# A change to a kernel

A Trainium2 kernel in raw Bass. Each change is traced through the code before it is run; then its result is given, and at the end why.

## The inputs

From the reference program:

~~~python
kernel_name = 'mk_gnn_ffn_d1_gnn_r16_a141a8'
~~~

The reference program's inputs, by name, type and shape:

~~~text
x: float32 [625, 512]
src: int32 [20000]
dst: int32 [20000]
edge_attr_512: float32 [20000, 512]
L0_gnn_path_coeffs: float32 [64]
L0_gnn_path_indices: int32 [64, 3]
L0_ffn_Wr: float32 [512, 64]
L0_ffn_sWg: float32 [2, 512, 512]
L0_ffn_sWu: float32 [2, 512, 512]
L0_ffn_sWd: float32 [2, 512, 512]
L0_ffn_Wg: float32 [64, 512, 512]
L0_ffn_Wu: float32 [64, 512, 512]
L0_ffn_Wd: float32 [64, 512, 512]
~~~

## The kernel

This version passes the check below. Parts that the changes do not touch are left out, as marked.

~~~python
import concourse.bass as bass
from concourse import mybir
ALU = mybir.AluOpType
ACT = mybir.ActivationFunctionType
AX = mybir.AxisListType
F32 = mybir.dt.float32
I32 = mybir.dt.int32
U32 = mybir.dt.uint32
RMAX = bass.bass_isa.ReduceOp.max
ds = bass.ds
def gnn_moe(nc, x, src, dst, edge_attr, path_coeffs, path_indices, w_router,
            s_gate, s_up, s_down, w_gate, w_up, w_down, out):
    sync, act, pool, pe, dve = nc.sync, nc.scalar, nc.gpsimd, nc.tensor, nc.vector
    N, D = x.shape
    NE_EDGES = src.shape[0]
    NP_PATHS = path_coeffs.shape[0]
    EXT = 32
    NSEG = D // EXT
    E = w_router.shape[1]
    F = w_gate.shape[2]
    TOPK = 6
    EPS = 1e-5
    P = 128
    BP = 125
    NB = N // BP
    KT = D // P
    FT = F // P
    QW = 4
    CW = 4
    EC = QW * CW
    GE = P * EC
    QE = GE // QW
    NG = -(-NE_EDGES // GE)
    NR = NG * QW
    SHORT = NE_EDGES - (NG - 1) * GE
    FQ, REST = divmod(SHORT, QE)
    EC0 = CW * FQ + 1
    WIN = P // QW
    MAXJ = (N - 1) // WIN
    PPQ = P // EXT
    NFT = NP_PATHS // PPQ
    PARTS = 4
    PP = NP_PATHS // PARTS
    HP = PP // 2
    SUB = 2 * PARTS
    FPP = NFT // PARTS
    TA, TC = 64, 32
    TB = TA + TC
    UG = EXT // FPP
    CAP = -(-N // TB) * TB
    MAXB = CAP // TB
    KA = 5
    YR = 8
    OFF = 8192
    LOW, HIGH = -3e38, 3e38
    MAXC = -(-(E + N * TOPK // TB) // 4) * 4
    TCR = MAXC + 4
    assert UG * PP == P and UG * NSEG == P
    NPAIR = N * TOPK
    LPP = -(-(E * CAP + TB) // P)
    assert s_gate.shape[0] == 2
    assert N == NB * BP and TCR <= P
    assert FQ == QW - 1 and 0 < REST <= P and NG % 2 == 0 and NR <= P
    def sb(name, shape, dt=F32):
        return nc.alloc_sbuf_tensor(name, shape, dt)
    ident = sb("ident", [P, P])
    X = sb("X", [BP, NB, D])
    WSZ = 2 * KT * F + FT * D
    GSZ = EC * D
    PSZ = EC * HP * EXT
    R_H = 4 * WSZ
    R_HT = R_H + NB * D
    R_HID = R_HT + KT * N
    R_N = R_HID + 2 * FT * BP
    R_PR = 4 * GSZ
    BIG = R_PR + 2 * PSZ
    big = sb("big", [P, BIG])
    xs, es = [[big[:, k * GSZ:(k + 1) * GSZ].rearrange("p (c d) -> p c d", c=EC) for k in ks]
              for ks in ((0, 2), (1, 3))]
    pr = [big[:, R_PR + k * PSZ:R_PR + (k + 1) * PSZ].rearrange("p (c d) -> p c d", c=EC) for k in (0, 1)]
    ring = big[:, 0:4 * WSZ]
    def weights_in(mem, o):
        gu = mem[:, o:o + 2 * KT * F].rearrange("p (w k f) -> p w k f", w=2, k=KT)
        d = mem[:, o + 2 * KT * F:o + WSZ].rearrange("p (j d) -> p j d", j=FT)
        return gu, d
    def weights(slot):
        return weights_in(ring, slot * WSZ)
# ... lines 88 to 90 left out
    H = hmem[0:BP, :].rearrange("p (b d) -> p b d", b=NB)
# ... lines 92 to 95 left out
    O_EV = 2 * EC * WIN
    O_PL = O_EV + 3 * D
    O_HID = NB * TOPK * E
# ... lines 99 to 107 left out
    at = [WSZ]
    def later(parts, size, dt=F32):
        o = at[0]
        at[0] += size
        assert at[0] <= BIG - R_N
        v = nodes[0:parts, o:o + size]
        return v if dt is F32 else v.bitcast(dt)
# ... lines 115 to 122 left out
    def for_lists(parts, size):
        o = at_list[0]
        at_list[0] += size
        assert at_list[0] <= R_N
        return big[0:parts, o:o + size]
# ... lines 128 to 131 left out
    rank6 = for_lists(BP, NB * TOPK).rearrange("p (b k) -> p b k", b=NB)
    desf = for_lists(BP, NB * TOPK)
    desf3 = desf.rearrange("p (b k) -> p b k", b=NB)
    cb = sb("cb", [P, E, MAXB - 1])[:, :, :]
    cnt = sb("cnt", [P, E])
    cs_ = [sb(f"cs{k}", [P, E])[:, :] for k in range(6)]
    dst_f = sb("dst_f", [P, NR * CW])
    dst_f3 = dst_f[:, :].rearrange("p (g r) -> p g r", r=CW)
    idx = sb("idx", [P, NR * CW], I32)
    idxx = sb("idxx", [P, EC], I32)
    wdst = sb("wdst", [P, NR * CW])
    nrow = sb("nrow", [P, NG])
    wdx = sb("wdx", [P, EC])
    nrx = sb("nrx", [P, 1])
    woff = sb("woff", [P, MAXJ + 1])
    iotaw = sb("iotaw", [P, N])
    opening = sb("opening", [P, 3 * SUB])
    rowv = sb("rowv", [NR, 4])
    wmax = sb("wmax", [P, 2])
    steps = sb("steps", [P, MAXJ])
    gtab = sb("gtab", [1, NG], I32)
    ntab = sb("ntab", [1, 1], I32)
    offs = sb("offs", [1, 2 * NP_PATHS], I32)
    praw = sb("praw", [1, 3 * NP_PATHS], I32)
    at_tmp = [R_PR + NB * D]
    def until_products(parts, size, dt=F32):
        o = at_tmp[0]
        at_tmp[0] += size
        assert at_tmp[0] <= BIG
        v = big[0:parts, o:o + size]
        return v if dt is F32 else v.bitcast(dt)
    segm, segi, mski = until_products(P, P), until_products(P, P, I32), until_products(P, P, I32)
    dst_r, src_r = until_products(NR, QE, I32), until_products(NR, QE, I32)
    dst_q, src_q, low_q = until_products(NR, QE), until_products(NR, QE), until_products(NR, QE)
    diag = until_products(NR, 2 * NR)
    quarter, quart_i = until_products(NR, P), until_products(NR, P, I32)
    ofgroup, lo_of = until_products(NR, NG), until_products(NR, NG)
    lane_i, lane = until_products(P, 1, I32), until_products(P, 1)
    fill = until_products(P, LPP * 4, I32).rearrange("p (r c) -> p r c", c=4)
    xn = big[0:BP, R_PR:R_PR + NB * D].rearrange("p (b d) -> p b d", b=NB)
# ... lines 172 to 183 left out
    idx8 = later(BP, NB * 8, U32).rearrange("p (b k) -> p b k", b=NB)
    e8 = later(BP, NB * 8).rearrange("p (b k) -> p b k", b=NB)
    pay = sb("pay", [BP, NB * TOPK, 4], I32)
    vals = sb("vals", [BP, NB, 1 + 2 * TOPK])
    rep8 = sb("rep8", [BP, NB, 8])
    rkm = sb("rkm", [BP, NB, KA])
    codes = sb("codes", [BP, NB, TOPK])
    one1 = sb("one1", [BP, NB * TB])
    oneh = [m.rearrange("p (b r) -> p b r", b=NB)
            for m in (one1[:, :], sel[0:BP, :, :].rearrange("p q u -> p (q u)")[:, 0:NB * TB])]
    mr = one1[:, 0:NB * (E + 2)].rearrange("p (b e) -> p b e", b=NB)
    idx_1 = sb("idx_1", [TB, E], I32)
    gs = sb("gs", [P, 2, E])
    halfm = sb("halfm", [P, 2])
    lin = sb("lin", [BP, 2, NB])
    desi = sb("desi", [BP, NB * TOPK], I32)
    ctab = sb("ctab", [P, 4], I32)
    crow = sb("crow", [1, TCR * 4], I32)
    Lg = sb("Lg", [TB, MAXC - E, 4], I32)
    Ls = sb("Ls", [P, 2, MAXC - E, 4], I32)
    none = [sb(f"none{k}", [2, 4], I32) for k in range(4)]
    gi = [sb(f"gi{k}", [TB, 1], I32) for k in range(4)]
    si = [sb(f"si{k}", [P, 2], I32) for k in range(4)]
    half = sb("half", [P, 2])
    sia = sb("sia", [P, 2, E], I32)
    mrow = sb("mrow", [1, E + 1], I32)
    yall = ring[:, 0:NB * TOPK * D].rearrange("p (b k d) -> p b k d", b=NB, k=TOPK)
    ps = nc.alloc_psum_tensor("ps", [P, 8 * 512], F32)
    def bank(k, n=512):
        return ps[:, 512 * k:512 * k + n]
    xn_d = nc.dram_tensor("xn_d", [N, D], F32).ap()
    h_d = nc.dram_tensor("h_d", [N, D], F32).ap()
    pair_d = nc.dram_tensor("pair_d", [P * LPP, 4], I32).ap()
    y_d = nc.dram_tensor("y_d", [(N + P - BP) * YR, D], F32).ap()
    ct_d = nc.dram_tensor("ct_d", [TCR, 4], I32).ap()
    def sem(name):
        return nc.alloc_semaphore(name)
    def at(t, *of):
        return isinstance(t, int) and t in of
    class Count:
        def __init__(self, eng, name):
            self.eng, self.sem, self.n = eng, sem(name), 0
        def __call__(self, ins):
            self.n += 1
            ins.then_inc(self.sem, 1)
            return self.n
        def own(self):
            self.eng.wait_ge(self.sem, self.n)
    V, A, G, T = Count(dve, "dve_n"), Count(act, "act_n"), Count(pool, "pool_n"), Count(pe, "pe_n")
    def VV(ins):
        V(ins)
        V.own()
    def after(eng, c, n=None):
        eng.wait_ge(c.sem, c.n if n is None else n)
    ticks, pe_ticks = sem("pool_ticks"), sem("pe_ticks")
    def pool_ready():
        pool.sem_inc(ticks, 1)
    def pe_ready():
        pe.sem_inc(pe_ticks, 1)
    def load(eng, name, *pairs, strided=False):
        s = sem(name)
        for o, i in pairs:
            eng.dma_start(o, i, allow_slow_non_contiguous=strided).then_inc(s, 16)
        return s, 16 * len(pairs)
    def rows(pairs_of):
        cut = BP // 16 * 16
        return [pairs_of(slice(0, cut)), pairs_of(slice(cut, BP))]
    e_in = [sem(f"e_in{k}") for k in (0, 1)]
    x_in = [sem(f"x_in{k}") for k in (0, 1)]
    part_ok = sem("part_ok")
    part_used = sem("part_used")
    def load_edges(s, first, until=None, quarters=range(QW), short=False):
        for h in quarters:
            if until is not None:
                sync.wait_ge(part_ok, until + 2 * h)
            if short and h == FQ:
                sync.dma_start(es[s][0:REST, CW * FQ, :], edge_attr[FQ * QE:SHORT, :]).then_inc(e_in[s], 16)
            else:
                sync.dma_start(es[s][:, CW * h:CW * (h + 1), :].rearrange("p r d -> p (r d)"),
                               edge_attr[ds(first + QE * h, QE), :].rearrange("(p r) d -> p (r d)", r=CW)
                               ).then_inc(e_in[s], 16)
    PER = 3
    def gather_sources(s, table, c0, until=None, chunks=EC):
        for c in range(chunks):
            if until is not None and c % PER == 0 and (c > 0 or not at(until, 0)):
                pool.wait_ge(part_used, until + c // PER)
            pool.indirect_dma_start(xs[s][:, c, :], None, xn_d[:, :],
                                    bass.IndirectOffsetOnAxis(ap=table[:, c0 + c:c0 + c + 1], axis=0)
                                    ).then_inc(x_in[s], 16)
    BA_ = 3
    def load_x(name, b0, b1):
        return load(sync, name, *rows(lambda r: (X[r, b0:b1, :], x.rearrange("(b p) d -> p b d", p=BP)[r, b0:b1])))
# ... lines 276 to 281 left out
    G(pool.affine_select(out=ident[:, :], in_=ident[:, :], compare_op=ALU.not_equal, fill=1.0,
                         base=0, pattern=[[-1, P]], channel_multiplier=1))
    G(pool.affine_select(out=tri[:, :], in_=ones[:, :], compare_op=ALU.is_gt, fill=0.0,
                         base=0, pattern=[[1, P]], channel_multiplier=-1))
    G(pool.iota(iotaw[:, :], pattern=[[1, N]], base=0, channel_multiplier=0,
                allow_small_or_imprecise_dtypes=True))
    G(pool.iota(woff[:, :], pattern=[[WIN, MAXJ + 1]], base=0, channel_multiplier=0,
                allow_small_or_imprecise_dtypes=True))
    G(pool.iota(steps[:, :], pattern=[[WIN, MAXJ]], base=WIN, channel_multiplier=0,
                allow_small_or_imprecise_dtypes=True))
    G(pool.iota(gtab[:, :], pattern=[[GE, NG]], base=SHORT - GE, channel_multiplier=0))
    G(pool.memset(es[0][:, CW * FQ, :], 0.0))
    g_rest = G.n
    G(pool.iota(lane_i[:, :], pattern=[[1, 1]], base=0, channel_multiplier=1))
    G(pool.iota(quart_i[:, :], pattern=[[0, P]], base=0, channel_multiplier=1))
    G(pool.iota(quarter[:, :], pattern=[[1, QW], [0, WIN]], base=0, channel_multiplier=0,
                allow_small_or_imprecise_dtypes=True))
    G(pool.affine_select(out=lo_of[:, :], in_=ones[0:NR, 0:NG], compare_op=ALU.is_ge, fill=0.0,
                         base=0, pattern=[[-QW, NG]], channel_multiplier=1))
    G(pool.iota(ioe[:, :], pattern=[[1, E]], base=0, channel_multiplier=0,
# ... lines 302 to 321 left out
    G(pool.affine_select(out=ofgroup[:, :], in_=lo_of[:, :], compare_op=ALU.is_ge, fill=0.0,
                         base=QW - 1, pattern=[[QW, NG]], channel_multiplier=-1))
    G(pool.memset(fill[:, :, 0:2], 1 << 20))
    g_const = G.n
    def by_lane(r):
        return r[FQ:QW, :].rearrange("g (p r) -> g p r", r=CW)[:, 0:REST, 0]
    V(dve.memset(dst_r[0:QW, :], -1))
    after(act, V)
    act.wait_ge(G.sem, g_src)
    def load_ends(name, r, ends):
        return load(act, name,
                    (r[QW:NR, :], ends[SHORT:NE_EDGES].rearrange("(g e) -> g e", e=QE)),
                    (r[0:FQ, :], ends[0:FQ * QE].rearrange("(g e) -> g e", e=QE)),
                    (by_lane(r), ends[FQ * QE:SHORT].rearrange("(g e) -> g e", g=1)), strided=True)
    s_src, n_src = load_ends("ld_src", src_r, src)
    s_dst, n_dst = load_ends("ld_dst", dst_r, dst)
    s_pi, n_pi = load(act, "ld_paths", (praw[:, :], path_indices.rearrange("(a n) c -> a (n c)", a=1)))
    cview = path_coeffs.rearrange("(t q) -> q t", q=PP)
    iview = path_indices.rearrange("(t q) c -> q t c", q=PP)
    pairs = []
    for qq in range(PARTS):
        pairs.append((cof[:, qq:qq + 1], cview[:, qq:qq + 1].unsqueeze(0).broadcast_to([UG, PP, 1])))
        pairs.append((i3i[:, qq:qq + 1], iview[:, qq, 2:3].unsqueeze(0).broadcast_to([UG, PP, 1])))
    s_co, n_co = load(sync, "ld_coef", *pairs, strided=True)
    act.wait_ge(G.sem, 3)
# ... lines 347 to 370 left out
    def store_rows(eng, name, b0, b1):
        return load(eng, name, *rows(lambda r: (xn_d.rearrange("(b p) d -> p b d", p=BP)[r, b0:b1], xn[r, b0:b1])))
    def x_there(b):
        if b in (0, BA_):
            dve.wait_ge(*(x_last if b else x_first))
# ... lines 376 to 380 left out
    sync.wait_ge(G.sem, g_rest)
    load_edges(0, 0, quarters=range(1, QW), short=True)
    act.wait_ge(s_xa, n_xa)
    s_wr, n_wr = load(act, "ld_router", (wr[:, :, :], w_router.rearrange("(p k) e -> p k e", k=KT)))
    act.wait_ge(G.sem, g_const)
    s_zero, n_zero = load(act, "fill_rows", (y_d[N * YR:, :], es[0][TC:TC + (P - BP) * YR, CW * FQ, :]))
    s_fill, n_fill = load(act, "fill_pairs", (pair_d.rearrange("(p r) c -> p r c", r=LPP), fill[:, :, :]))
    after(dve, G, g_const)
    dve.wait_ge(s_src, n_src)
# ... lines 390 to 394 left out
        ins = pe.transpose(bank(0)[:, NR * r:NR * (r + 1)],
                           src_q.rearrange("g (p r) -> g r p", r=CW)[:, r, :], ident[0:NR, 0:NR])
# ... lines 397 to 407 left out
    V(dve.tensor_reduce(lo, low_q, axis=AX.X, op=ALU.min))
# ... lines 409 to 431 left out
    v_win = V.n
    VV(dve.tensor_reduce(wmax[:, 0:1], bank(2)[:, NR:2 * NR], axis=AX.X, op=ALU.max))
    VV(dve.tensor_scalar(steps[:, :], steps[:, :], wmax[:, 0:1], None, ALU.is_le))
    VV(dve.tensor_reduce(wmax[:, 1:2], steps[:, :], axis=AX.X, op=ALU.add))
    VV(dve.tensor_copy(ntab[:, :], wmax[0:1, 1:2]))
    dve.wait_ge(s_pi, n_pi)
    VV(dve.tensor_scalar(offs[:, :].rearrange("p (n c) -> p n c", c=2),
                         praw[:, :].rearrange("p (n c) -> p n c", c=3)[:, :, 0:2], float(EXT), None, ALU.mult))
    v_tab = V.n
    dve.wait_ge(s_co, n_co)
    VV(dve.tensor_single_scalar(mski[:, :], segi[:, :], 2 * P - PP, op=ALU.bitwise_and))
    VV(dve.scalar_tensor_tensor(segm[:, :], mski[:, :], float(P), segm[:, :], ALU.is_equal, ALU.mult))
    VV(dve.tensor_scalar(i3f[:, :], i3i[:, :], 1.0, None, ALU.add))
    for qq in range(PARTS):
        V(dve.tensor_scalar(sel[:, qq, :], segm[:, :], i3f[:, qq:qq + 1], cof[:, qq:qq + 1],
                            ALU.is_equal, ALU.mult))
# ... lines 448 to 455 left out
    v_sel = V.n
    def rows_stored(eng):
        eng.wait_ge(s_xa, n_xa)
        eng.wait_ge(s_xb, n_xb)
    sync.wait_ge(x_in[0], 16 * EC0)
    sync.wait_ge(s_zero, n_zero)
    load_edges(1, SHORT)
    after(pool, V, v_idx)
    rows_stored(pool)
    gather_sources(0, idx, 0, chunks=EC0)
# ... lines 466 to 470 left out
    ev_ok, tp_ok, evt_ok, sel_ok, sum_ok = (sem(n) for n in ("ev_ok", "tp_ok", "evt_ok", "sel_ok", "sum_ok"))
# ... lines 472 to 474 left out
    BA, BS, BM = 0, 2, 3
    def edge_bank(qq):
        return bank(BA + qq % 2)
    def one_hots(t, s, bias, c0=0, c1=EC, chunks=EC):
        if c0 == 0 and not at(t, 0, 1):
            act.wait_ge(part_used, SUB * t - SUB)
        for c in range(c0, min(c1, chunks)):
            ins = act.activation(onehot[s][:, c, :], iotaw[:, 0:WIN], ACT.Abs, bias=bias(c))
        if c1 < chunks:
            return
        ins.then_inc(oh_ab, 1)
        act.wait_ge(oh_ab, t + 1)
        act.activation(onehot[s][:, 0:chunks, :], onehot[s][:, 0:chunks, :], ACT.Relu, scale=-1.0,
                       bias=ones[:, 0:1]).then_inc(oh_ok, 1)
    def place_rows(t, bias):
        if not at(t, 0):
            act.wait_ge(put_ok, NB * t)
        act.activation(place, iotaw[:, :], ACT.Abs, bias=bias).then_inc(pl_ab, 1)
        act.wait_ge(pl_ab, t + 1)
        act.activation(place, place, ACT.Relu, scale=-1.0, bias=ones[:, 0:1]).then_inc(place_ok, 1)
    def products(t, s, edges, sources, chunks=EC):
        for k in range(SUB):
            rg = regs[k % 2]
            dve.load(rg, offs[0:1, 2 * HP * k:2 * HP * (k + 1)])
            if k == 0:
                dve.wait_ge(e_in[s], edges)
                dve.wait_ge(x_in[s], sources)
            if k > 1 or not at(t, 0):
                dve.wait_ge(part_used, SUB * t + k - 1)
            for p in range(HP):
                o1 = dve.snap(rg[2 * p], min_val=0, max_val=D - EXT)
                o2 = dve.snap(rg[2 * p + 1], min_val=0, max_val=D - EXT)
                ins = dve.tensor_tensor(pr[k % 2][:, 0:chunks, EXT * p:EXT * (p + 1)],
                                        xs[s][:, 0:chunks, ds(o1, EXT)], es[s][:, 0:chunks, ds(o2, EXT)], ALU.mult)
                if p == HP - 1:
                    ins.then_inc(part_ok, 1)
                if k <= EC // PER and (p % PER == PER - 1 or p == HP - 1):
                    dve.memset(opening[:, PER * k + p // PER:PER * k + p // PER + 1], 0.0)
    def contract(t, s, k, chunks=EC):
        h0 = HP * EXT * (k % 2)
        pe.wait_ge(part_ok, SUB * t + k + 1)
        if k == 0:
            pe.wait_ge(oh_ok, t + 1)
        if k % 2 == 0 and (k > 2 or not at(t, 0)):
            pe.wait_ge(evt_ok, PARTS * t + k // 2 - 1)
        for r in range(CW):
            for h in range(QW):
                if CW * h + r >= chunks:
                    continue
                ins = pe.matmul(edge_bank(k // 2)[WIN * h:WIN * (h + 1), h0:h0 + HP * EXT],
                                onehot[s][:, CW * h + r, :], pr[k % 2][:, CW * h + r, :], start=r == 0,
                                stop=r == min(CW, chunks - CW * h) - 1)
        ins.then_inc(part_used, 1)
    def evict(t, qq):
        act.wait_ge(part_used, SUB * t + 2 * qq + 2)
        if qq > 0 or not at(t, 0):
            act.wait_ge(tp_ok, PARTS * t + qq)
        act.activation(ev.rearrange("p (u q) -> p u q", q=PP),
                       edge_bank(qq).rearrange("p (q u) -> p u q", q=PP), ACT.Copy).then_inc(ev_ok, 1)
    def turn(t, qq):
        pe.wait_ge(ev_ok, PARTS * t + qq + 1)
        for f in range(FPP):
            ins = pe.transpose(edge_bank(qq)[:, P * f:P * (f + 1)], ev[:, P * f:P * (f + 1)], ident[:, :])
        ins.then_inc(tp_ok, 1)
    def evict_turned(t, qq):
        act.wait_ge(tp_ok, PARTS * t + qq + 1)
        if qq > 0 or not at(t, 0):
            act.wait_ge(sel_ok, PARTS * t + qq)
        act.activation(evT, edge_bank(qq), ACT.Copy).then_inc(evt_ok, 1)
    def select(t, qq):
        pe.wait_ge(evt_ok, PARTS * t + qq + 1)
        if qq == 0 and not at(t, 0):
            pe.wait_ge(sum_ok, t)
        for f in range(FPP):
            ins = pe.matmul(bank(BS)[:, P * f:P * (f + 1)], evT[:, P * f:P * (f + 1)], sel[:, qq, :],
                            start=qq == 0 and f == 0, stop=qq == PARTS - 1 and f == FPP - 1)
        ins.then_inc(sel_ok, 1)
    def evict_sums(t):
        act.wait_ge(sel_ok, PARTS * t + PARTS)
        if not at(t, 0):
            act.wait_ge(put_ok, NB * t)
        act.activation(sums, bank(BS), ACT.Copy).then_inc(sum_ok, 1)
    def put(t, blocks, start=False, stop=False):
        pe.wait_ge(sum_ok, t + 1)
        pe.wait_ge(place_ok, t + 1)
        for b in blocks:
            pe.matmul(bank(BM + b)[0:BP, :], place[:, BP * b:BP * (b + 1)], sums,
                      start=start, stop=stop).then_inc(put_ok, 1)
    def add_block(b):
        xv = X[:, b, :].rearrange("p (i u) -> p i u", u=EXT)
        return dve.tensor_tensor(xv, xv, bank(BM + b)[0:BP, :].rearrange("p (u i) -> p i u", u=EXT), ALU.add)
    after(act, V, v_win)
    after(act, G, g_const)
    one_hots(0, 0, lambda c: wdst[:, c:c + 1], chunks=EC0)
    rows_stored(dve)
    dve.wait_ge(s_fill, n_fill)
    after(dve, V, v_sel)
    after(pe, V, v_sel)
    for t in range(NG):
        s = t % 2
        if 0 < t < NG - 1:
            load_edges(1 - s, SHORT + t * GE, SUB * t)
        if t < NG - 1:
            gather_sources(1 - s, idx, EC * (t + 1), SUB * t)
        chunks = EC if t else EC0
        products(t, s, 16 * QW * (t // 2 + 1), 16 * EC * (t // 2) + 16 * (EC if s else EC0), chunks)
        for k in range(SUB):
            contract(t, s, k, chunks)
            q = PARTS * t + k // 2 - 1
            if q >= 0 and k % 2 == 0:
                turn(q // PARTS, q % PARTS)
                evict_turned(q // PARTS, q % PARTS)
            if q >= 0 and k % 2 == 1:
                select(q // PARTS, q % PARTS)
            if k % 2 == 1:
                evict(t, k // 2)
            if t > 0 and k == 1:
                evict_sums(t - 1)
            if t > 0 and 2 <= k < 2 + NB:
                put(t - 1, range(k - 2, k - 1), start=t == 1)
            if t + 1 < NG and 2 <= k < 6:
                one_hots(t + 1, 1 - s, lambda c: wdst[:, EC * (t + 1) + c:EC * (t + 1) + c + 1],
                         CW * (k - 2), CW * (k - 1))
            if k == SUB - 1:
                place_rows(t, nrow[:, t:t + 1])
    turn(NG - 1, PARTS - 1)
    evict_turned(NG - 1, PARTS - 1)
    select(NG - 1, PARTS - 1)
    evict_sums(NG - 1)
    put(NG - 1, range(NB), stop=True)
    gu_in = [sem(f"gu_in{k}") for k in range(4)]
    d_in = [sem(f"d_in{k}") for k in range(4)]
    def load_shared(e, gu, d):
        return load(sync, f"ld_shared{e}",
                    (gu[:, 0], s_gate[e].rearrange("(p k) f -> p k f", k=KT)),
                    (gu[:, 1], s_up[e].rearrange("(p k) f -> p k f", k=KT)),
                    (d, s_down[e].rearrange("(j p) d -> p j d", p=P)))
    def load_gate_up(e, k):
        gu, d = weights(k)
        for o, i in ((gu[:, 0], w_gate), (gu[:, 1], w_up)):
            sync.dma_start(o, i[ds(e, 1), :, :].rearrange("a (p k) f -> p (a k) f", k=KT)).then_inc(gu_in[k], 16)
    def load_down(e, k):
        gu, d = weights(k)
        sync.dma_start(d.rearrange("p (h m) d -> p h (m d)", m=2),
                       w_down[ds(e, 1), :, :].rearrange("a (h p m) d -> p (a h) (m d)", p=P, m=2)
                       ).then_inc(d_in[k], 16)
    def load_expert(e, k):
        load_gate_up(e, k)
        load_down(e, k)
    for t in range(2):
        sync.wait_ge(part_ok, SUB * (NG - 1) + 3 * t)
        load_gate_up(t, t)
        sync.wait_ge(part_ok, SUB * (NG - 1) + 3 * t + 2)
        load_down(t, t)
    dve.nop().then_inc(added_ok, 1)
    def more_item(j, g, first, chunks):
        x = j * NG + g
        t = x + NG
        c0 = g * EC
        load_edges(1, first, short=chunks < EC)
        pool.wait_ge(part_ok, SUB * t)
        pool_ready()
        pool.tensor_copy(idxx[:, :], idx[:, ds(c0, EC)]).then_inc(idxx_ok, 1)
        pool.wait_ge(idxx_ok, x + 1)
        pool_ready()
        gather_sources(1, idxx, 0, chunks=chunks)
        dve.wait_ge(added_ok, NB * x + NB + 1)
        dve.tensor_scalar(wdx[:, :], wdst[:, ds(c0, EC)], woff[:, ds(j + 1, 1)], None, ALU.add)
        dve.tensor_scalar(nrx[:, :], nrow[:, ds(g, 1)], woff[:, ds(j + 1, 1)], None, ALU.subtract
                          ).then_inc(more_ok, 1)
        products(t, 1, 16 * QW * (NG // 2 + x + 1),
                 16 * EC * (NG // 2) + 16 * EC0 + j * (16 * EC0 + 16 * EC * (NG - 1)) + 16 * EC * g, chunks)
        act.wait_ge(more_ok, x + 1)
        one_hots(t, 1, lambda c: wdx[:, c:c + 1], chunks=chunks)
        place_rows(t, nrx[:, :])
        for qq in range(PARTS):
            contract(t, 1, 2 * qq, chunks)
            contract(t, 1, 2 * qq + 1, chunks)
            evict(t, qq)
            turn(t, qq)
            evict_turned(t, qq)
            select(t, qq)
        evict_sums(t)
        pe.wait_ge(added_ok, NB * x + NB + 1)
        put(t, range(NB), start=True, stop=True)
        dve.wait_ge(put_ok, NB * t + NB)
        for b in range(NB):
            add_block(b).then_inc(added_ok, 1)
    none_left = sem("none_left")
    with nc.If(nmax > 0):
# ... lines 665 to 667 left out
        with nc.Fori(0, nmax) as j:
            sync.wait_ge(part_ok, SUB * (j * NG + NG))
            more_item(j, 0, 0, EC0)
            with nc.Fori(1, NG) as g:
                first = sync.value_load(gtab[0:1, ds(g, 1)], min_val=0, max_val=NE_EDGES - GE)
                sync.wait_ge(part_ok, SUB * (j * NG + g + NG))
                more_item(j, g, first, EC)
        for b in range(NB):
# ... lines 676 to 678 left out
    y_out = [sem(f"y_out{s}") for s in range(4)]
    pool.wait_ge(s_fill, n_fill)
    for s in range(4):
        for k in (0, 1):
            pool.dma_start(none[s][k:k + 1, :], src[0:4].unsqueeze(0)).then_inc(y_out[s], 16)
    sync.wait_ge(part_used, nparts)
    shw = [load_shared(0, *shared)]
    load_expert(2, 2)
    def add_messages(b):
        dve.wait_ge(put_ok, NB * (NG - 1) + b + 1)
        VV(add_block(b))
# ... lines 690 to 696 left out
    BC, BEU, BT, BEG, BH, BY = 2, 3, 4, 5, 6, 7
    QF = E // 4
# ... lines 699 to 728 left out
    UPS = 8
    v_spread = {}
    UP = [(w, j, k) for w in (0, 1) for j in range(FT) for k in range(KT)]
    def shared_up_part(u, og, ou, n0, n1):
        b = u % NB
        for w, j, k in UP[n0:n1]:
            ins = pe.matmul(bank((og, ou)[w])[:, BP * j:BP * (j + 1)], shared[0][:, w, k, P * j:P * (j + 1)],
                            hT[:, k, BP * b:BP * (b + 1)], start=k == 0, stop=k == KT - 1)
        if n1 == len(UP):
            ins.then_inc(ge_ok, 1)
    def shared_up(u, og, ou, lag=1):
        if u % NB == 0:
            pe.wait_ge(*shw[u // NB])
        if u in v_spread:
            after(pe, V, v_spread[u])
        pe.wait_ge(he_ok, u + lag)
        shared_up_part(u, og, ou, 0, len(UP))
    def shared_hidden(u, og, ou):
        if u == 0:
            act.wait_ge(s_h, n_h)
        act.wait_ge(ge_ok, u + 1)
        act.wait_ge(he_ok, u + 1)
        act.activation(sg_e, bank(og)[:, 0:FT * BP], ACT.Silu).then_inc(se_ok, 1)
        dve.wait_ge(se_ok, u + 1)
        dve.wait_ge(de_ok, u + 1)
        dve.tensor_tensor(hids, sg_e, bank(ou)[:, 0:FT * BP], ALU.mult).then_inc(he_ok, 1)
    def shared_down(u, o, stop=True):
        pe.wait_ge(he_ok, u + 2)
        pe.wait_ge(ye_ok, u + 1 if o == BEG else u)
        for j in range(FT):
            ins = pe.matmul(bank(o)[0:BP, :], hids[:, BP * j:BP * (j + 1)], shared[1][:, j, :],
                            start=j == 0, stop=stop and j == FT - 1)
        ins.then_inc(de_ok, 1)
    def shared_add(u, o):
        b = u % NB
        dve.wait_ge(de_ok, u + 2)
        dve.wait_ge(ye_ok, u + 1)
        if u == 0:
            after(dve, A, a_x)
        dve.tensor_tensor(X[:, b, :], X[:, b, :], bank(o)[0:BP, :], ALU.add).then_inc(ye_ok, 1)
    def keep_clock(n):
        for _ in range(n):
            pe.matmul(bank(BC), weights(0)[0][:, 0, 0, 0:P], weights(0)[0][:, 0, 0, :], start=True, stop=True)
    def route(b):
        after(pe, A, a_ht[b])
        if b > 2:
            after(pe, A, a_lg[b - 3])
        for k in range(KT):
            ins = pe.matmul(lg[b], hT[:, k, BP * b:BP * (b + 1)], wr[:, k, :], start=k == 0, stop=k == KT - 1)
        T(ins)
        after(act, T)
        A(act.activation(lgs[:, b, 0:E], lg[b], ACT.Copy))
        a_lg.append(A.n)
# ... lines 782 to 838 left out
        ins = pe.matmul(rank[:, b + 1:], ones[0:BP, 0:BP],
                        msk[:, b, :].unsqueeze(1).broadcast_to([BP, NB - 1 - b, E]),
                        start=False, stop=b == NB - 2)
# ... lines 842 to 844 left out
        ins = pe.matmul(bank(BY)[:, 0:E], ones[0:BP, :], msk[:, b, :], start=b == 0, stop=b == NB - 1)
# ... lines 846 to 857 left out
    C = 1 + 2 * TOPK
    def mark(e):
        if e >= 2:
            after(dve, T, t_list[e - 2])
        V(dve.tensor_tensor(oneh[e % 2], iotaw[0:BP, 1:1 + TB].unsqueeze(1).broadcast_to([BP, NB, TB]),
                            rkm[:, :, e:e + 1].broadcast_to([BP, NB, TB]), ALU.is_equal))
        v_mark[e] = V.n
    def pick(e, o):
        after(pe, V, v_mark[e])
        for b in range(NB):
            ins = pe.matmul(o, oneh[e % 2][:, b, :], vals[:, b, :], start=b == 0, stop=b == NB - 1)
        t_list[e] = T(ins)
    FILL = (7, 10, 14, 17, 19)
# ... lines 871 to 900 left out
    def sums_of(k):
        if k >= 2:
            dve.wait_ge(en_ok, k - 1)
        VV(dve.tensor_tensor(hot, idxf[:, :, k:k + 1].broadcast_to([BP, NB, E]),
                             ioe[0:BP, :].unsqueeze(1).broadcast_to([BP, NB, E]), ALU.is_equal))
        VV(dve.tensor_tensor(lgs[:, :, 0:E], hot, rk, ALU.mult))
        V(dve.tensor_tensor(entry[k % 2][:, :, 0, :], hot, codes[:, :, k:k + 1].broadcast_to([BP, NB, E]), ALU.mult))
        V(dve.tensor_tensor(entry[k % 2][:, :, 1, :], hot, vals[:, :, 1 + k:2 + k].broadcast_to([BP, NB, E]), ALU.mult))
        VV(dve.tensor_reduce(desf3[:, :, k], lgs[:, :, 0:E], axis=AX.X, op=ALU.add))
        VV(dve.scalar_tensor_tensor(rank6[:, :, k], idxf[:, :, k], -float(CAP), desf3[:, :, k], ALU.mult, ALU.add))
    def ranks(k):
        VV(dve.tensor_tensor(oneh[k % 2], iotaw[0:BP, 0:TB].unsqueeze(1).broadcast_to([BP, NB, TB]),
                             rank6[:, :, k:k + 1].broadcast_to([BP, NB, TB]), ALU.is_equal))
        v_entry[k] = V.n
    def entries(k):
        sums_of(k)
        ranks(k)
    def enter(k):
        after(pe, V, v_entry[k])
        for b in range(NB):
            ins = pe.matmul(table, oneh[k % 2][:, b, :], entry[k % 2][:, b].rearrange("p w e -> p (w e)"),
                            start=k == 0 and b == 0, stop=k == TOPK - 1 and b == NB - 1)
        ins.then_inc(en_ok, 1)
    def take_table():
        dve.wait_ge(en_ok, TOPK)
        V(dve.tensor_copy(two, table.rearrange("p (w e) -> p w e", w=2)))
        VV(dve.tensor_scalar(idx_1[:, KA:E], table[:, KA:E], float(YR * OFF), None, ALU.add))
        VV(dve.tensor_single_scalar(idx_1[:, KA:E], idx_1[:, KA:E], 3, op=ALU.logical_shift_right))
        return V.n
# ... lines 930 to 959 left out
    def pairs_out(first, end):
        for m in range(first, end):
            pool.indirect_dma_start(pair_d[:, :], bass.IndirectOffsetOnAxis(ap=desi[:, m:m + 1], axis=0),
                                    pay[:, m, :], None).then_inc(s_pair, 16)
    def has_more(eng, t):
        flag = mrow[0:1, t:t + 1] if isinstance(t, int) else crow[0:1, ds(4 * t + 2, 1)]
        return eng.value_load(flag, min_val=0, max_val=1) > 0
    def gather(s, t, at_):
        def rows_of(n):
            if isinstance(t, int):
                row = idx_1[0:n, t:t + 1]
            else:
                row = gi[s][0:n, 0:1]
            pool.indirect_dma_start(xg[s][0:n], None, h_d[:, :],
                                    bass.IndirectOffsetOnAxis(ap=row, axis=0),
                                    bounds_check=N - 1, oob_is_err=False).then_inc(g_in[s], 16)
        if at(t, *range(KA)):
            rows_of(TB)
            return
        more = has_more(pool, t)
        if not isinstance(t, int):
            pool.tensor_copy(gi[s][:, :], Lg[:, ds(at_, 1), 0]).then_inc(gi_ok, 1)
            pool.wait_ge(gi_ok, t - (E - 1))
        pool_ready()
# ... lines 984 to 1008 left out
        def turned(n):
            for k in range(KT):
                ins = pe.transpose(bank(BT)[:, TB * k:TB * k + n],
                                   xg[s].rearrange("p (q k) -> p k q", k=KT)[0:n, k, :], ident[0:n, 0:n])
            ins.then_inc(tr_ok, 1)
# ... lines 1014 to 1029 left out
        def row_of(k):
            return sia[:, k, t:t + 1] if isinstance(t, int) else si[s][:, k:k + 1]
        def rows_out(k, w):
            pool.indirect_dma_start(y_d.rearrange("r (h d) -> (r h) d", d=w),
                                    bass.IndirectOffsetOnAxis(ap=row_of(k), axis=0),
                                    yb[s][:, k * D // 2:k * D // 2 + w], None,
                                    bounds_check=N * YR * D // w - 1, oob_is_err=False
                                    ).then_inc(y_out[s], 16)
# ... lines 1038 to 1042 left out
    def gate_up_item(t, s, loads):
# ... lines 1044 to 1054 left out
        W = F // 4
# ... lines 1056 to 1063 left out
        W = F // 2
# ... lines 1065 to 1087 left out
        def further():
            pe.transpose(bank(BH)[:, 2 * P:3 * P], hid[k2][:, 2 * P:3 * P], ident[:, :])
# ... lines 1090 to 1101 left out
    def down(t, s, at_, used, loaded):
# ... lines 1103 to 1108 left out
        W = D // 4
# ... lines 1110 to 1116 left out
        W = D // 2
# ... lines 1118 to 1123 left out
        W = D // 4
# ... lines 1125 to 1212 left out
    VV(dve.tensor_reduce(cs_[0], cb, axis=AX.X, op=ALU.add))
# ... lines 1214 to 1223 left out
    O = Count(dve, "ov_n")
    def OO(ins):
        O(ins)
        O.own()
    with nc.If(nquad > QF):
# ... lines 1229 to 1264 left out
        with nc.Fori(QF, nquad) as i:
            o = 4 * (i - QF)
            sync.wait_ge(y_ok, 4 * i + 1)
            for s in range(4):
# ... lines 1269 to 1271 left out
                sync.wait_ge(g_in[s], 16 * i)
                sync.dma_start(Lg[:, ds(o + s, 1), :], pair_d[ds(row, TB), :].unsqueeze(1)).then_inc(ov_in, 16)
                for h in range(P // TA):
                    sync.dma_start(Ls[TA * h:TA * (h + 1), 0, ds(o + s, 1), :],
                                   pair_d[ds(row, TA), :].unsqueeze(1)).then_inc(ov_in, 16)
                for h in range(P // TC):
                    sync.dma_start(Ls[TC * h:TC * (h + 1), 1, ds(o + s, 1), :],
                                   pair_d[ds(row + TA, TC), :].unsqueeze(1)).then_inc(ov_in, 16)
            n_ov = 64 * (1 + P // TA + P // TC)
            dve.wait_ge(ov_in, n_ov * (i - QF) + n_ov)
# ... lines 1282 to 1294 left out
    def rows_of_block(b):
        return y_d[BP * b * YR:(BP * b + P) * YR, :].rearrange("(p k) d -> p k d", k=YR)
    ov = out.rearrange("(b p) d -> p b d", p=BP)
    tot = ring[0:BP, 3 * WSZ:3 * WSZ + NB * D].rearrange("p (b d) -> p b d", b=NB)
    def read_rows(b, k):
        return load(sync, f"ld_y{b}_{k}", (yall[:, b, k:k + 3], rows_of_block(b)[:, k:k + 3]))
    yl = [[read_rows(b, k) for k in (0, 3)] for b in range(NB)]
    outs = []
    def sum_rows(b):
        for y in yl[b]:
            dve.wait_ge(*y)
        VV(dve.tensor_tensor(yall[0:BP, b, 0:3], yall[0:BP, b, 0:3], yall[0:BP, b, 3:6], ALU.add))
        VV(dve.tensor_tensor(tot[:, b, :], yall[0:BP, b, 0], yall[0:BP, b, 1], ALU.add))
        VV(dve.tensor_tensor(tot[:, b, :], tot[:, b, :], yall[0:BP, b, 2], ALU.add))
    def sum_three(b):
        dve.wait_ge(*yl[b][1])
        VV(dve.tensor_tensor(tot[:, b, :], yall[0:BP, b, 3], yall[0:BP, b, 4], ALU.add))
        VV(dve.tensor_tensor(tot[:, b, :], tot[:, b, :], yall[0:BP, b, 5], ALU.add))
        VV(dve.tensor_tensor(X[:, b, :], X[:, b, :], tot[:, b, :], ALU.add))
    three_ok = sem("three_ok")
    def three_rows(b, o):
        pe.wait_ge(*yl[b][0])
        for k in range(3):
            ins = pe.matmul(bank(o)[0:BP, :], ident[0:BP, 0:BP], yall[0:BP, b, k], start=False, stop=k == 2)
        ins.then_inc(three_ok, 1)
    def store(b):
        after(sync, V)
        outs.append(load(sync, f"st_out{b}", *rows(lambda r: (ov[r, b], X[r, b, :]))))
    def finish(b):
        dve.wait_ge(ye_ok, NB + 2 + b)
        VV(dve.tensor_tensor(X[:, b, :], X[:, b, :], tot[:, b, :], ALU.add))
        store(b)
    def add_down(b, o):
        dve.wait_ge(three_ok, b - (NB - 3))
        VV(dve.tensor_tensor(X[:, b, :], X[:, b, :], bank(o)[0:BP, :], ALU.add))
        store(b)
# ... lines 1331 to 1350 left out
_INS = ["x", "src", "dst", "edge_attr_512", "L0_gnn_path_coeffs", "L0_gnn_path_indices", "L0_ffn_Wr",
        "L0_ffn_sWg", "L0_ffn_sWu", "L0_ffn_sWd", "L0_ffn_Wg", "L0_ffn_Wu", "L0_ffn_Wd"]
def kernel(**inputs):
    import numpy as _np
    import concourse.bacc as _bacc
    from concourse import mybir as _mybir
    from concourse.bass_utils import run_bass_kernel_spmd as _run
    nc = _bacc.Bacc("TRN2", target_bir_lowering=False, num_devices=1)
    arrays, args = {}, []
    for name in _INS:
        a = _np.ascontiguousarray(inputs[name])
        arrays[f"in_{name}"] = a
        args.append(nc.dram_tensor(f"in_{name}", a.shape, _mybir.dt.from_np(a.dtype), kind="ExternalInput").ap())
    args.append(nc.dram_tensor("out_0", inputs["x"].shape, F32, kind="ExternalOutput").ap())
# ... lines 1365 to 1368 left out
~~~

## The check

Each version is built for the chip and then run in the instruction-level simulator with its race detector on. The run must end, and the outputs must be finite and agree with the reference within bounds. A version can fail by a data race, a semaphore race, a deadlock, NaN or inf, wrong values, a read of memory that it has not written, or a refusal by the build. The simulator fills memory that was never written with NaN and refuses most reads of bytes that still belong to an earlier tile.

## Change 1, to the kernel above

~~~diff
--- before.py
+++ after.py
@@ -26,7 +26,7 @@
     KT = D // P
     FT = F // P
     QW = 4
-    CW = 4
+    CW = 5
     EC = QW * CW
     GE = P * EC
     QE = GE // QW
@@ -34,15 +34,18 @@
     NR = NG * QW
     SHORT = NE_EDGES - (NG - 1) * GE
     FQ, REST = divmod(SHORT, QE)
-    EC0 = CW * FQ + 1
+    RC = -(-REST // P)
+    RL = REST // RC
+    EC0 = CW * FQ + RC
     WIN = P // QW
     MAXJ = (N - 1) // WIN
     PPQ = P // EXT
     NFT = NP_PATHS // PPQ
     PARTS = 4
     PP = NP_PATHS // PARTS
-    HP = PP // 2
-    SUB = 2 * PARTS
+    SPQ = 4
+    HP = PP // SPQ
+    SUB = SPQ * PARTS
     FPP = NFT // PARTS
     TA, TC = 64, 32
     TB = TA + TC
@@ -60,7 +63,7 @@
     LPP = -(-(E * CAP + TB) // P)
     assert s_gate.shape[0] == 2
     assert N == NB * BP and TCR <= P
-    assert FQ == QW - 1 and 0 < REST <= P and NG % 2 == 0 and NR <= P
+    assert FQ == QW - 1 and RL * RC == REST > 0 and RC <= CW and NG % 2 == 0 and NR <= P
     def sb(name, shape, dt=F32):
         return nc.alloc_sbuf_tensor(name, shape, dt)
     ident = sb("ident", [P, P])
@@ -132,11 +135,9 @@
     rank6 = for_lists(BP, NB * TOPK).rearrange("p (b k) -> p b k", b=NB)
     desf = for_lists(BP, NB * TOPK)
     desf3 = desf.rearrange("p (b k) -> p b k", b=NB)
-    cb = sb("cb", [P, E, MAXB - 1])[:, :, :]
-    cnt = sb("cnt", [P, E])
-    cs_ = [sb(f"cs{k}", [P, E])[:, :] for k in range(6)]
-    dst_f = sb("dst_f", [P, NR * CW])
-    dst_f3 = dst_f[:, :].rearrange("p (g r) -> p g r", r=CW)
+    cb = later(P, E * (MAXB - 1)).rearrange("p (e m) -> p e m", e=E)
+    cnt = later(P, E)
+    cs_ = [later(P, E) for _ in range(6)]
     idx = sb("idx", [P, NR * CW], I32)
     idxx = sb("idxx", [P, EC], I32)
     wdst = sb("wdst", [P, NR * CW])
@@ -145,21 +146,23 @@
     nrx = sb("nrx", [P, 1])
     woff = sb("woff", [P, MAXJ + 1])
     iotaw = sb("iotaw", [P, N])
-    opening = sb("opening", [P, 3 * SUB])
+    opening = sb("opening", [P, HP // 2 * SUB])
     rowv = sb("rowv", [NR, 4])
     wmax = sb("wmax", [P, 2])
     steps = sb("steps", [P, MAXJ])
     gtab = sb("gtab", [1, NG], I32)
     ntab = sb("ntab", [1, 1], I32)
     offs = sb("offs", [1, 2 * NP_PATHS], I32)
-    praw = sb("praw", [1, 3 * NP_PATHS], I32)
-    at_tmp = [R_PR + NB * D]
+    assert NB * D <= 2 * PSZ
+    at_tmp = [2 * GSZ]
     def until_products(parts, size, dt=F32):
         o = at_tmp[0]
         at_tmp[0] += size
-        assert at_tmp[0] <= BIG
+        assert at_tmp[0] <= 3 * GSZ
         v = big[0:parts, o:o + size]
         return v if dt is F32 else v.bitcast(dt)
+    praw = until_products(1, 3 * NP_PATHS, I32)
+    dst_f3 = until_products(P, NR * CW).rearrange("p (g r) -> p g r", r=CW)
     segm, segi, mski = until_products(P, P), until_products(P, P, I32), until_products(P, P, I32)
     dst_r, src_r = until_products(NR, QE, I32), until_products(NR, QE, I32)
     dst_q, src_q, low_q = until_products(NR, QE), until_products(NR, QE), until_products(NR, QE)
@@ -188,25 +191,25 @@
     rep8 = sb("rep8", [BP, NB, 8])
     rkm = sb("rkm", [BP, NB, KA])
     codes = sb("codes", [BP, NB, TOPK])
-    one1 = sb("one1", [BP, NB * TB])
+    one1 = later(BP, NB * TB)
     oneh = [m.rearrange("p (b r) -> p b r", b=NB)
             for m in (one1[:, :], sel[0:BP, :, :].rearrange("p q u -> p (q u)")[:, 0:NB * TB])]
     mr = one1[:, 0:NB * (E + 2)].rearrange("p (b e) -> p b e", b=NB)
-    idx_1 = sb("idx_1", [TB, E], I32)
-    gs = sb("gs", [P, 2, E])
+    idx_1 = later(TB, E, I32)
+    gs = later(P, 2 * E).rearrange("p (w e) -> p w e", w=2)
     halfm = sb("halfm", [P, 2])
     lin = sb("lin", [BP, 2, NB])
     desi = sb("desi", [BP, NB * TOPK], I32)
     ctab = sb("ctab", [P, 4], I32)
-    crow = sb("crow", [1, TCR * 4], I32)
-    Lg = sb("Lg", [TB, MAXC - E, 4], I32)
-    Ls = sb("Ls", [P, 2, MAXC - E, 4], I32)
+    crow = later(1, TCR * 4, I32)
+    Lg = later(TB, (MAXC - E) * 4, I32).rearrange("p (t c) -> p t c", c=4)
+    Ls = later(P, 2 * (MAXC - E) * 4, I32).rearrange("p (w t c) -> p w t c", w=2, c=4)
     none = [sb(f"none{k}", [2, 4], I32) for k in range(4)]
     gi = [sb(f"gi{k}", [TB, 1], I32) for k in range(4)]
     si = [sb(f"si{k}", [P, 2], I32) for k in range(4)]
     half = sb("half", [P, 2])
-    sia = sb("sia", [P, 2, E], I32)
-    mrow = sb("mrow", [1, E + 1], I32)
+    sia = later(P, 2 * E, I32).rearrange("p (w e) -> p w e", w=2)
+    mrow = later(1, E + 1, I32)
     yall = ring[:, 0:NB * TOPK * D].rearrange("p (b k d) -> p b k d", b=NB, k=TOPK)
     ps = nc.alloc_psum_tensor("ps", [P, 8 * 512], F32)
     def bank(k, n=512):
@@ -255,14 +258,15 @@
     def load_edges(s, first, until=None, quarters=range(QW), short=False):
         for h in quarters:
             if until is not None:
-                sync.wait_ge(part_ok, until + 2 * h)
+                sync.wait_ge(part_ok, until + 4 * h)
             if short and h == FQ:
-                sync.dma_start(es[s][0:REST, CW * FQ, :], edge_attr[FQ * QE:SHORT, :]).then_inc(e_in[s], 16)
+                sync.dma_start(es[s][0:RL, CW * FQ:CW * FQ + RC, :].rearrange("p r d -> p (r d)"),
+                               edge_attr[FQ * QE:SHORT, :].rearrange("(p r) d -> p (r d)", r=RC)).then_inc(e_in[s], 16)
             else:
                 sync.dma_start(es[s][:, CW * h:CW * (h + 1), :].rearrange("p r d -> p (r d)"),
                                edge_attr[ds(first + QE * h, QE), :].rearrange("(p r) d -> p (r d)", r=CW)
                                ).then_inc(e_in[s], 16)
-    PER = 3
+    PER = 2
     def gather_sources(s, table, c0, until=None, chunks=EC):
         for c in range(chunks):
             if until is not None and c % PER == 0 and (c > 0 or not at(until, 0)):
@@ -290,7 +294,7 @@
     G(pool.iota(steps[:, :], pattern=[[WIN, MAXJ]], base=WIN, channel_multiplier=0,
                 allow_small_or_imprecise_dtypes=True))
     G(pool.iota(gtab[:, :], pattern=[[GE, NG]], base=SHORT - GE, channel_multiplier=0))
-    G(pool.memset(es[0][:, CW * FQ, :], 0.0))
+    G(pool.memset(es[0][:, CW * FQ:CW * FQ + RC, :], 0.0))
     g_rest = G.n
     G(pool.iota(lane_i[:, :], pattern=[[1, 1]], base=0, channel_multiplier=1))
     G(pool.iota(quart_i[:, :], pattern=[[0, P]], base=0, channel_multiplier=1))
@@ -324,7 +328,7 @@
     G(pool.memset(fill[:, :, 0:2], 1 << 20))
     g_const = G.n
     def by_lane(r):
-        return r[FQ:QW, :].rearrange("g (p r) -> g p r", r=CW)[:, 0:REST, 0]
+        return r[FQ:QW, :].rearrange("g (p r) -> g p r", r=CW)[:, 0:RL, 0:RC]
     V(dve.memset(dst_r[0:QW, :], -1))
     after(act, V)
     act.wait_ge(G.sem, g_src)
@@ -332,10 +336,10 @@
         return load(act, name,
                     (r[QW:NR, :], ends[SHORT:NE_EDGES].rearrange("(g e) -> g e", e=QE)),
                     (r[0:FQ, :], ends[0:FQ * QE].rearrange("(g e) -> g e", e=QE)),
-                    (by_lane(r), ends[FQ * QE:SHORT].rearrange("(g e) -> g e", g=1)), strided=True)
+                    (by_lane(r), ends[FQ * QE:SHORT].rearrange("(g p r) -> g p r", g=1, r=RC)), strided=True)
     s_src, n_src = load_ends("ld_src", src_r, src)
     s_dst, n_dst = load_ends("ld_dst", dst_r, dst)
-    s_pi, n_pi = load(act, "ld_paths", (praw[:, :], path_indices.rearrange("(a n) c -> a (n c)", a=1)))
+    s_pi, n_pi = load(act, "ld_paths", (praw, path_indices.rearrange("(a n) c -> a (n c)", a=1)))
     cview = path_coeffs.rearrange("(t q) -> q t", q=PP)
     iview = path_indices.rearrange("(t q) c -> q t c", q=PP)
     pairs = []
@@ -436,7 +440,7 @@
     VV(dve.tensor_copy(ntab[:, :], wmax[0:1, 1:2]))
     dve.wait_ge(s_pi, n_pi)
     VV(dve.tensor_scalar(offs[:, :].rearrange("p (n c) -> p n c", c=2),
-                         praw[:, :].rearrange("p (n c) -> p n c", c=3)[:, :, 0:2], float(EXT), None, ALU.mult))
+                         praw.rearrange("p (n c) -> p n c", c=3)[:, :, 0:2], float(EXT), None, ALU.mult))
     v_tab = V.n
     dve.wait_ge(s_co, n_co)
     VV(dve.tensor_single_scalar(mski[:, :], segi[:, :], 2 * P - PP, op=ALU.bitwise_and))
@@ -508,25 +512,25 @@
                                         xs[s][:, 0:chunks, ds(o1, EXT)], es[s][:, 0:chunks, ds(o2, EXT)], ALU.mult)
                 if p == HP - 1:
                     ins.then_inc(part_ok, 1)
-                if k <= EC // PER and (p % PER == PER - 1 or p == HP - 1):
-                    dve.memset(opening[:, PER * k + p // PER:PER * k + p // PER + 1], 0.0)
+                if k <= EC // PER and p % 2 == 1:
+                    dve.memset(opening[:, HP // 2 * k + p // 2:HP // 2 * k + p // 2 + 1], 0.0)
     def contract(t, s, k, chunks=EC):
-        h0 = HP * EXT * (k % 2)
+        h0 = HP * EXT * (k % SPQ)
         pe.wait_ge(part_ok, SUB * t + k + 1)
         if k == 0:
             pe.wait_ge(oh_ok, t + 1)
-        if k % 2 == 0 and (k > 2 or not at(t, 0)):
-            pe.wait_ge(evt_ok, PARTS * t + k // 2 - 1)
+        if k % SPQ == 0 and (k >= 2 * SPQ or not at(t, 0)):
+            pe.wait_ge(evt_ok, PARTS * t + k // SPQ - 1)
         for r in range(CW):
             for h in range(QW):
                 if CW * h + r >= chunks:
                     continue
-                ins = pe.matmul(edge_bank(k // 2)[WIN * h:WIN * (h + 1), h0:h0 + HP * EXT],
+                ins = pe.matmul(edge_bank(k // SPQ)[WIN * h:WIN * (h + 1), h0:h0 + HP * EXT],
                                 onehot[s][:, CW * h + r, :], pr[k % 2][:, CW * h + r, :], start=r == 0,
                                 stop=r == min(CW, chunks - CW * h) - 1)
         ins.then_inc(part_used, 1)
     def evict(t, qq):
-        act.wait_ge(part_used, SUB * t + 2 * qq + 2)
+        act.wait_ge(part_used, SUB * t + SPQ * (qq + 1))
         if qq > 0 or not at(t, 0):
             act.wait_ge(tp_ok, PARTS * t + qq)
         act.activation(ev.rearrange("p (u q) -> p u q", q=PP),
@@ -567,8 +571,9 @@
     after(act, G, g_const)
     one_hots(0, 0, lambda c: wdst[:, c:c + 1], chunks=EC0)
     rows_stored(dve)
-    dve.wait_ge(s_fill, n_fill)
     after(dve, V, v_sel)
+    after(pool, V, v_sel)
+    pool.wait_ge(s_fill, n_fill)
     after(pe, V, v_sel)
     for t in range(NG):
         s = t % 2
@@ -580,22 +585,23 @@
         products(t, s, 16 * QW * (t // 2 + 1), 16 * EC * (t // 2) + 16 * (EC if s else EC0), chunks)
         for k in range(SUB):
             contract(t, s, k, chunks)
-            q = PARTS * t + k // 2 - 1
-            if q >= 0 and k % 2 == 0:
+            q = PARTS * t + k // SPQ - 1
+            if q >= 0 and k % SPQ == 0:
                 turn(q // PARTS, q % PARTS)
                 evict_turned(q // PARTS, q % PARTS)
-            if q >= 0 and k % 2 == 1:
+            if q >= 0 and k % SPQ == 2:
                 select(q // PARTS, q % PARTS)
-            if k % 2 == 1:
-                evict(t, k // 2)
-            if t > 0 and k == 1:
+            if k % SPQ == SPQ - 1:
+                evict(t, k // SPQ)
+            if t > 0 and k == 2:
                 evict_sums(t - 1)
-            if t > 0 and 2 <= k < 2 + NB:
-                put(t - 1, range(k - 2, k - 1), start=t == 1)
-            if t + 1 < NG and 2 <= k < 6:
+            b = k // 2 - 2
+            if t > 0 and k % 2 == 0 and 0 <= b < NB:
+                put(t - 1, range(b, b + 1), start=t == 1)
+            if t + 1 < NG and k % 2 == 1 and 0 <= b < QW:
                 one_hots(t + 1, 1 - s, lambda c: wdst[:, EC * (t + 1) + c:EC * (t + 1) + c + 1],
-                         CW * (k - 2), CW * (k - 1))
-            if k == SUB - 1:
+                         CW * b, CW * b + CW)
+            if k == SUB - 2:
                 place_rows(t, nrow[:, t:t + 1])
     turn(NG - 1, PARTS - 1)
     evict_turned(NG - 1, PARTS - 1)
@@ -622,9 +628,9 @@
         load_gate_up(e, k)
         load_down(e, k)
     for t in range(2):
-        sync.wait_ge(part_ok, SUB * (NG - 1) + 3 * t)
+        sync.wait_ge(part_ok, SUB * (NG - 1) + 6 * t)
         load_gate_up(t, t)
-        sync.wait_ge(part_ok, SUB * (NG - 1) + 3 * t + 2)
+        sync.wait_ge(part_ok, SUB * (NG - 1) + 6 * t + 4)
         load_down(t, t)
     dve.nop().then_inc(added_ok, 1)
     def more_item(j, g, first, chunks):
@@ -648,8 +654,8 @@
         one_hots(t, 1, lambda c: wdx[:, c:c + 1], chunks=chunks)
         place_rows(t, nrx[:, :])
         for qq in range(PARTS):
-            contract(t, 1, 2 * qq, chunks)
-            contract(t, 1, 2 * qq + 1, chunks)
+            for k in range(SPQ * qq, SPQ * (qq + 1)):
+                contract(t, 1, k, chunks)
             evict(t, qq)
             turn(t, qq)
             evict_turned(t, qq)
@@ -1355,7 +1361,7 @@
     import concourse.bacc as _bacc
     from concourse import mybir as _mybir
     from concourse.bass_utils import run_bass_kernel_spmd as _run
-    nc = _bacc.Bacc("TRN2", target_bir_lowering=False, num_devices=1)
+    nc = _bacc.Bacc("TRN2", target_bir_lowering=False, num_devices=1, dynamic_dma_scratch_size=8192)
     arrays, args = {}, []
     for name in _INS:
         a = _np.ascontiguousarray(inputs[name])
~~~

### Trace

1. Diff inventory.
- CW 4→5, so EC, GE, QE, NG, NR, GSZ and PSZ all change.
- RC and RL are new; EC0 = CW·FQ+RC.
- SPQ=4, so HP is halved and SUB is doubled.
- The assert on REST is relaxed.
- `cb`, `cnt`, `cs_`, `one1`, `idx_1`, `gs`, `crow`, `Lg`, `Ls`, `sia`, `mrow` move into `later`.
- `praw` and `dst_f3` move to `until_products`, which now sits at 2·GSZ..3·GSZ.
- `load_edges` gets new thresholds and a short quarter of RL lanes by RC chunks; PER becomes 2.
- The memset of `es[0]` covers RC chunks; `by_lane` and `load_ends` follow.
- `products`, `contract`, `evict` and the main loop are re-indexed by SPQ.
- `dve.wait_ge(s_fill…)` becomes two waits on pool.
- Weight loads use new `part_ok` thresholds; `more_item` loops over k.
- The DMA scratch is set to 8192.

2. Shapes. The asserts narrow them but do not print them. The code is consistent with D=512, NB=4, N=500 and 64 paths: NSEG=16, UG=8, PP=16, FPP=4. Before, QE=512 and GE=2048, and the old asserts need an even NG, FQ=3 and 0<REST≤128. NE_EDGES=20000 gives NG=10, SHORT=1568, REST=32. After: GE=2560, QE=640, NG=8, SHORT=2080, FQ=3, REST=160, RC=2, RL=80, EC0=17, NR=32. Every assert then holds, and RC is needed precisely because REST exceeds 128. Step 10 tests how much hangs on the value 20000.

3. Scratch overlay. Slots 0 and 2 are `xs`, 1 and 3 are `es`. With GSZ=10240 words, `until_products` covers 20480..30720, exactly `xs[1]`. Does the gather of item 1 overwrite live scratch? `after(pool, V, v_sel)` and `pool.wait_ge(s_fill, n_fill)` stand before the loop that issues `gather_sources(1, …)`. `praw` is read before `v_sel`. The first gather, into `xs[0]`, and `load_edges(1, …)`, into slot 3, lie elsewhere. Products write `pr`, from 40960, which holds only `xn`; `rows_stored(dve)` covers that. Dropping the DVE wait on `s_fill` is therefore sound. Scratch sum with E=64: about 5430 words of 10240. It fits.

4. Space. `big` goes from 40960 to 46080 words, +20 KiB. About 2.6k words leave separate tensors and 8 KiB leave the scratch. Several allocations are left out, so the total cannot be formed. Early writers of the moved `gs` or `mrow` are left out too.

5. `contract`, t=0. k=0..3 write bank 0 at h0=0,128,256,384; k=4..7 write bank 1; k=8 returns to bank 0 and waits `evt_ok`≥1, the eviction of qq=0's turned bank. For t=1, k=0 waits `evt_ok`≥3, so qq=2 has left bank 0. The `start=r==0` clears bits over a whole bank × quadrant, but each 128-column group has finished its accumulation before the next starts, so only bits of completed sums go. For 17 chunks, h=3 has r=0,1 and stops at r=1.

6. `products` and the gathers. Item k waits `part_used`≥16t+k−1, so `pr[k%2]` is free. `opening` peaks at k=10: column 2·10+1=21, of 32. The gather of 20 chunks waits up to 16t+9; PE reaches that without needing item t+1. `load_edges` waits 16t+4h, up to 16t+12: reachable.

7. Loop ordering. At k=2 `select` precedes `evict_sums(t-1)`. `put` runs at k=4,6,8,10; `one_hots` at k=5,7,9,11 covers chunks 0..19; `place_rows` at k=14 waits `put_ok`≥4t, already issued by PE at k=10. No cycle appears. Weight loads begin at `part_ok`≥16·7=112, when `xs[0]` and `es[0]` are finished; slots 0 and 1 end below 20480 if F=512.

8. The short quarter. `by_lane` puts edge 1920+2p+r at lane p, column r, and the edge load uses `"(p r) d"` with r=RC: the same order. The memset covers chunks 15 and 16, and `sync.wait_ge(G.sem, g_rest)` orders it before the edge DMA. Values agree. Who else touches chunk CW·FQ of `es[0]`?

9. `fill_rows`, an unchanged line, reads `es[0][TC:TC + (P - BP) * YR, CW * FQ, :]`: lanes 32..55 of chunk 15, relied on as zeros. It is issued on act after `s_xa` and `g_const`. The sync queue issues `load_edges(0, 0, quarters=range(1, QW), short=True)` after `g_rest`, whose last quarter writes `es[0][0:RL, …]`. Before, this wrote lanes 0..31 of the chunk, disjoint from 32..55. Now it writes lanes 0..79 of chunks 15 and 16, covering all 24 source lanes. Is there an order? Act waits no `e_in[0]`; sync waits no `s_zero` before this load, only later before `load_edges(1, SHORT)`. The Trainium skill's DMA page says nothing orders DMAs across the engines and only a completion semaphore does. The overlap is a write against a read of the same SBUF bytes with no edge.

10. Dependence on the value 20000. The passing code has the same unordered pair of queues, so its REST had to be at most TC=32. Afterwards RL exceeds 64 whenever RC≥2; only a new REST of at most 32 would stay disjoint, and the new RC machinery would then serve nothing. Left-out lines 347 to 370 and 376 to 380 might hold an act wait, but none printed does.

11. Consequence for values. The padding rows of `y_d` reach only lanes 125..127 of `yall`, while sums use `0:BP`. The result would probably still be right, so the fault shows as a race rather than as wrong values.

12. Forecast. The pipeline re-indexing and the scratch move hold. The widened short-quarter edge load, 80 lanes, meets the zero-source read of `fill_rows` with no semaphore between them, early and on every schedule. A refusal over space is the lesser risk. A data race is forecast.

Verdict before the run: it fails with a data race (chance of passing: 9 in 100).

### Result

The version failed with a data race.

~~~text
RaceCondition: Single-core race (core 0)
READ(big) without proper synchronization with prior op WRITE(big) that updates e_in0 to 64, but this READ only waited on e_in0 >= 0. Both are SDMA packets (numbered per (queue, engine) ring, over the whole run, in the order their producers registered them): prior is packets on HWDGE queue of SP (qSPDynamicHW) engines 0,1,2,3,4,5,6,7,8,9,10,11,12,13,14,15 (#17 on engine 0); current is packets on HWDGE queue of Activation (qActDynamicHW) engines 0,1,2,3,4,5,6,7,8,9,10,11 (#10 on engine 0): different DMA queues, and nothing but a waited semaphore orders packets across queues. Remedy: wait the ear [cut]
Prior Instruction I-149 :  SP DMACopy out=[dt.float32@big_set+17920:[[46080, 80], [1, 1024]]] in=[dt.float32@in_edge_attr_512_set+983040:[[1024, 80], [1, 1024]]] queue=qSPDynamicHW mode=Copy oob_is_err=True cce_op=AluOpType.bypass single_packet=False ant_dge_precooked=True  update:S[e_in0]+=16
Current Instruction I-153 : ACT DMACopy wait:S[pool_n]>=28 out=[dt.float32@y_d_set+2560000:[[512, 24], [1, 512]]] in=[dt.float32@big_set+1492480:[[46080, 24], [1, 512]]] queue=qActDynamicHW mode=Copy oob_is_err=True cce_op=AluOpType.bypass single_packet=False ant_dge_precooked=True  update:S[fill_rows]+=16
~~~

## Trying a fix

Step 9 found this fault: I-149 is the 80-lane short-quarter load raising `e_in0` to 64, and I-153 is `fill_rows`, reading 24 lanes at column 17920 without waiting for it. Moving the read to the zeroed lanes from RL separates them as before, without a new wait.

~~~diff
--- before.py
+++ after.py
@@ -65,4 +65,5 @@
     assert N == NB * BP and TCR <= P
     assert FQ == QW - 1 and RL * RC == REST > 0 and RC <= CW and NG % 2 == 0 and NR <= P
+    assert RL + (P - BP) * YR <= P
     def sb(name, shape, dt=F32):
         return nc.alloc_sbuf_tensor(name, shape, dt)
@@ -388,5 +389,5 @@
     s_wr, n_wr = load(act, "ld_router", (wr[:, :, :], w_router.rearrange("(p k) e -> p k e", k=KT)))
     act.wait_ge(G.sem, g_const)
-    s_zero, n_zero = load(act, "fill_rows", (y_d[N * YR:, :], es[0][TC:TC + (P - BP) * YR, CW * FQ, :]))
+    s_zero, n_zero = load(act, "fill_rows", (y_d[N * YR:, :], es[0][RL:RL + (P - BP) * YR, CW * FQ, :]))
     s_fill, n_fill = load(act, "fill_pairs", (pair_d.rearrange("(p r) c -> p r c", r=LPP), fill[:, :, :]))
     after(dve, G, g_const)
~~~

The load writes lanes 0 to 79, while the read takes 80 to 103, zeroed by the memset that the wait on `pool_n` >= 28 covers. The kept wait on `s_zero` still precedes later loads into `es[0]`. The new assert holds with 104 of 128 lanes, and no space is added. The remaining risk is a hidden race or stale read among the many tensors moved into `later`, whose early writers may lie in left-out lines. A pass is more likely than not. Chance of passing: 77 in 100.

The patched version passed the check.

The run confirms that the patched version passes the simulator and its race detector; it was not run on a chip. The patch cures the fault: it adds no wait and gives up no overlap and no part of the change. The new assert only guards the lane count at build time, and no run tested it alone.

## Why change 1 failed

The rule comes from the message and the Trainium skill's DMA page: only a waited semaphore orders packets of two queues. In the passing kernel these two queues were unordered as well. What protected them was lane separation: the load wrote `0:REST`. The message gives a new SHORT of 1920+160=2080 and a GE of 2560, so NE_EDGES leaves 32 when divided by the old QE of 512. The old REST was therefore 32, and lanes 0 to 31 end just below TC=32, where the read begins.

On a chip the padding rows could get edge data, but the printed reductions use `yall[0:BP, …]`, so on those lines the output is unharmed (not run).

The trace in hindsight. The forecast was right. Step 9 decided it, with the exact pair and lanes.

Step 2 guessed "NB=4, N=500": the message's 2560000/512=5000=N·YR gives N=625 and NB=5. From that guess, step 7's "`put` runs at k=4,6,8,10" misses k=12; "waits `put_ok`≥4t" should be 5t, and "already issued by PE at k=10" should be k=12. Its no-cycle conclusion stands. Step 3's "about 5430 words" becomes 5622 at the guessed E=64 and still fits. Step 4's "About 2.6k words" becomes about 2961 at that E.

Offsets 17920 and 983040 confirm EC=20 and QE=640; the 80 rows of 1024 elements confirm RL=80, RC=2 and REST=160; 46080 confirms BIG. The build reached simulation, and the pass of the patched version settles the doubts over space and re-indexing as far as the check goes. NE_EDGES=20000 is `src.shape[0]`, as the inputs give it.

To carry over. When a change widens a DMA's lanes or chunks in a buffer, list every other access that borrows the lanes or chunks formerly left free, such as a zero source with a fixed start lane. For each one, show that the bytes still stay apart, or find the waited semaphore between the two.
